# A change to a kernel

A Trainium2 kernel in raw Bass. Each change is traced through the code before it is run; then its result is given, and at the end why.

## The inputs

From the reference program:

~~~python
kernel_name = 'mk_conv_preact_d2_conv_nhwc32_b144b7'
_drawn_inputs = setup_inputs
def setup_inputs(seed: int = 0):
    np.random.seed(seed)
    _w = jnp.asarray
    def _rec_inputs():
        import jax
        import jax.numpy as jnp
        _gk = jax.random.key(seed)
        x = -7.109e-05 + 0.9999 * jax.random.normal(jax.random.fold_in(_gk, 1), (8, 512, 512, 32), jnp.float32)
        return x
    x = _rec_inputs()
    def _L0_conv_setup():
        import jax, jax.numpy as jnp
        import numpy as np
        B, H, Wd, C = (8, 512, 512, 32)
        MODES = 32
        key = jax.random.key(seed)
        k1, k2 = jax.random.split(key)
        x = jax.random.normal(k1, (B, H, Wd, C), dtype=jnp.float32)
        scale = (2.0 / (C + C)) ** 0.5
        W = jax.random.normal(k2, (MODES, MODES, C, C), dtype=jnp.float32) * scale
        return {'x': x, 'W': W}
    _L0_conv_all = _L0_conv_setup()
    _L0_conv_in = {k: v for k, v in _L0_conv_all.items() if k in ('W', )}
    del _L0_conv_all
    def _L1_conv_setup():
        import jax, jax.numpy as jnp
        import numpy as np
        from jax import lax
        EPSILON = 1e-06
        def _sobel_kernels(channels, dtype):
            kx = np.array([[1, 0, -1], [2, 0, -2], [1, 0, -1]], np.float32) / 4.0
            ky = np.array([[1, 2, 1], [0, 0, 0], [-1, -2, -1]], np.float32) / 4.0
            kx = jnp.asarray(np.tile(kx[:, :, None, None], [1, 1, 1, channels]), dtype)
            ky = jnp.asarray(np.tile(ky[:, :, None, None], [1, 1, 1, channels]), dtype)
            return (kx, ky)
        def _avg_pool3_same(x):
            dims, strides = ((1, 3, 3, 1), (1, 1, 1, 1))
            sums = lax.reduce_window(x, jnp.array(0, x.dtype), lax.add, dims, strides, 'SAME')
            ones = jnp.ones((1, x.shape[1], x.shape[2], 1), x.dtype)
            counts = lax.reduce_window(ones, jnp.array(0, x.dtype), lax.add, dims, strides, 'SAME')
            return sums / counts
        def _depthwise3(x, kernel):
            c = x.shape[-1]
            return lax.conv_general_dilated(x, kernel, window_strides=(1, 1), padding='SAME', dimension_numbers=('NHWC', 'HWIO', 'NHWC'), feature_group_count=c)
        key = jax.random.key(seed)
        x = jax.random.normal(key, (8, 512, 512, 32), dtype=jnp.float32)
        return {'x': x}
    _L1_conv_all = _L1_conv_setup()
    _L1_conv_in = {k: v for k, v in _L1_conv_all.items() if k in ()}
    del _L1_conv_all
    return {
        "x": x,
        "L0_conv_W": _L0_conv_in["W"],
    }
def setup_inputs(seed=0):
    import zlib
    import numpy as np
    out = dict(_drawn_inputs(seed))
    spreads = {}
    factors = {}
    for name, (base, spread) in spreads.items():
        noise = np.random.default_rng([zlib.crc32(name.encode()), seed]).standard_normal(out[name].shape)
        drawn = base * np.exp(spread * noise) if base else spread * noise
        out[name] = jnp.asarray(drawn.astype(out[name].dtype))
    for name, factor in factors.items():
        out[name] = (out[name] * factor).astype(out[name].dtype)
    return out
~~~

## The kernel

This version passes the check below. Parts that the changes do not touch are left out, as marked.

~~~python
from contextlib import ExitStack
import numpy as np
import concourse.bass as bass
from concourse import mybir
F32 = mybir.dt.float32
F32R = mybir.dt.float32r
ALU = mybir.AluOpType
ACT = mybir.ActivationFunctionType
AX = mybir.AxisListType
B, H, W, C = 8, 512, 512, 32
N = 512
MODES = 32
GROUP = 2
GROUPS = C // GROUP
BG = B * GROUPS
P = 128
RI = 2 * MODES
EPS_GN = 1e-5
EPS_GRAD = 1e-6
CG = 2
CH = C // CG
HG = GROUPS // CG
PH = 4
ROWS = P // PH
UP = W // PH
UG = UP + 2
SPAN = UG * GROUP
RB = 2
VALID = ROWS - 4
BLOCKS = (H - 8) // VALID
TILES = BLOCKS // RB
STRIP = 8
STRIP0 = H - STRIP
TURNS = CG * B
STEPS = TILES * HG
XSLOTS = 3
SIDE = P // 2
CW = 64
CHUNKS = W // CW
HB = H // P
XRING = 4
STREAMS = 2
SUB = CW // STREAMS
WPARTS = W // STREAMS // P
ZRING = 4
def tables():
    k = np.arange(MODES)
    ang = 2 * np.pi * np.outer(np.arange(N), k) / N
    cos, sin = np.cos(ang), np.sin(ang)
    fh = np.concatenate([cos, -sin], 1).reshape(HB, P, RI).transpose(1, 0, 2)
    at = np.arange(W)
    column = PH * (at % UP) + at // UP
    fw = np.stack([np.concatenate([cos, -sin], 1), np.concatenate([sin, cos], 1)], 1)[column]
# ... lines 54 to 56 left out
    rows = np.concatenate([cos * alpha, sin * alpha], 1).T / N
# ... lines 58 to 61 left out
    ew[:, 0, UP + 1] = 0.5 * (rows[:, -1] + rows[:, -2])
    ew[:, 1, UP + 1] = -(1.5 * rows[:, -1] + 0.5 * rows[:, -2])
    ew = np.tile(ew.reshape(RI, PH * UG), (2, 1))
    both = np.tile(np.concatenate([cos, -sin], 1).T / N, (2, 1))
    eh = np.concatenate([both[:, VALID * i:VALID * i + ROWS] for i in range(BLOCKS)] + [both[:, STRIP0:]] * (ROWS // STRIP), 1)
    pool = sum(np.eye(H, k=d) for d in (-1, 0, 1))
    pool[0] *= 1.5
# ... lines 69 to 72 left out
    hm = np.zeros((P, 3, 2, 2, P))
# ... lines 74 to 97 left out
def spectral_gradient_kernel(nc, x, w_modes, tab, out, od, strip_y):
    ctx = ExitStack()
    with ctx:
        def sb(name, shape, dt=F32, at=ctx):
            return at.enter_context(nc.sbuf_tensor(name, shape, dt))
        def ps(name, shape, at):
            return at.enter_context(nc.psum_tensor(name, shape, F32))
        def sem(name):
            return ctx.enter_context(nc.semaphore(name))
# ... lines 107 to 109 left out
        hmat = sb("hmat", [P, 3, 2, 2, P], F32R)
# ... lines 111 to 116 left out
        spectra = ExitStack()
        with spectra:
# ... lines 119 to 123 left out
            owner = sb("owner_t", [P, RB, B], at=spectra)
            ws_t = sb("ws_t", [RI, 2, P], at=spectra)
            wt = sb("wt", [P, MODES // 4, MODES, C], at=spectra)
            xs = sb("xs", [RI, B, C, MODES], at=spectra)
            ag = sb("ag", [P, B, GROUPS, 2], at=spectra)
            forward_pass(nc, sb, ps, sem, x, w_modes, tab, fh_t, fw_t, ident, ones, onerow, owner, ws_t, wt, xs, ag, eps_t)
            modes_pass(nc, sb, ps, sem, od, tab, ident, ones, onerow, owner, ws_t, wt, xs, ag, ew_hi, ew_lo,
                       eh_t, hmat, ghost_t, mean1, gscale, strip_mean, strip_scale)
        gradient_pass(nc, sb, ps, sem, x, out, od, strip_y, ew_hi, ew_lo, eh_t, hmat, ghost_t, mean1,
                      gscale, strip_mean, strip_scale, eps_t)
def need(engine, semaphore, count):
    if not (isinstance(count, int) and count <= 0):
        engine.wait_ge(semaphore, count)
def alone(engine, passed):
    engine.sem_inc(passed, 1)
def rolled(engine, count, body):
    body(0)
    with engine.Fori(1, count) as i:
        body(i)
def forward_pass(nc, sb, ps, sem, x, w_modes, tab, fh_t, fw_t, ident, ones, onerow, owner, ws_t, wt, xs, ag, eps_t):
    with ExitStack() as fwd:
# ... lines 145 to 151 left out
        xps = ps("xps", [RI, C * MODES], fwd)
# ... lines 153 to 157 left out
        modes_done, modes_used = sem("modes_done"), sem("modes_used")
        half_merged, passed = sem("half_merged"), sem("forward_passed")
# ... lines 160 to 163 left out
        TP = 512 // P
        PARTS = WPARTS * CH // TP
        with nc.Block() as block:
            @block.sync
            def _(sp):
                for t, name in loads:
                    sp.dma_start(t[:], tab[name]).then_inc(tables_in, 16)
                def image(b):
                    for k in range(CG):
                        for i in range(CHUNKS):
                            need(sp, z_done, (b * CG + k) * CHUNKS + i + 1 - XRING)
                            need(sp, chunk_counted, (b * CG + k) * CHUNKS + i + 1 - XRING)
                            sp.dma_start(xa[:, i % XRING], x_v[k * B + b, :, :, i * CW * CH:(i + 1) * CW * CH]
                                         ).then_inc(loaded[i % XRING], 16)
                rolled(sp, B, image)
            @block.gpsimd
            def _(pool):
                nc.gpsimd.memset(eps_t[:], EPS_GRAD)
                for r in range(4):
                    for s in range(MODES // 4):
                        pool.dma_start(wt[r * C:(r + 1) * C, s], w_v[r, :, s]).then_inc(weights_in, 16)
                pool.wait_ge(weights_in, 16 * MODES)
            @block.tensor
            def _(pe):
                pe.wait_ge(tables_in, 16 * len(loads))
                def image(b):
                    for k in range(CG):
                        blk = b * CG + k
                        for j in range(CHUNKS):
                            chunk = blk * CHUNKS + j
                            pe.wait_ge(loaded[j % XRING], 16 * (blk * (CHUNKS // XRING) + j // XRING + 1))
                            need(pe, z_used, chunk - ZRING + 1)
                            alone(pe, passed)
                            for t in range(HB):
                                for h in range(STREAMS):
                                    last = nc.tensor.matmul(
                                        zps[j % ZRING][h * RI:(h + 1) * RI], fh_t[:, t],
                                        xa[:, j % XRING, t, h * 512:(h + 1) * 512],
                                        start=(t == 0), stop=(t == HB - 1))
                            last.then_inc(z_done, 1)
                        pe.wait_ge(z_used, (blk + 1) * CHUNKS)
                        for o in range(PARTS):
                            need(pe, t_used, blk * PARTS + o - 1)
                            alone(pe, passed)
                            for c in range(TP):
                                part, ch = (o * TP + c) // CH, (o * TP + c) % CH
                                last = nc.tensor.transpose(tps[o % 2][:, c * P:(c + 1) * P],
                                                           zs[:, k, part * P:(part + 1) * P, ch], ident[:])
                            last.then_inc(t_done, 1)
                        if k == 0:
                            need(pe, modes_used, b)
                        for part in range(WPARTS):
                            pe.wait_ge(t_used, blk * PARTS + (part + 1) * (PARTS // WPARTS))
                            for h in range(STREAMS):
                                for ri in range(2):
                                    first, final = (part, h, ri) == (0, 0, 0), (part, h, ri) == (WPARTS - 1, STREAMS - 1, 1)
                                    last = nc.tensor.matmul(
                                        xps[:, k * 512:(k + 1) * 512], fw_t[:, part, h, ri],
                                        zt[:, part * CH:(part + 1) * CH, h, ri * MODES:(ri + 1) * MODES],
                                        start=first, stop=final)
                        last.then_inc(modes_done, 1)
                rolled(pe, B, image)
            @block.scalar
            def _(act):
                def image(b):
                    for k in range(CG):
                        blk = b * CG + k
                        for j in range(CHUNKS):
                            act.wait_ge(z_done, blk * CHUNKS + j + 1)
                            need(act, modes_done, blk - 1)
                            nc.scalar.activation(zs[:, k, j * SUB:(j + 1) * SUB], zps[j % ZRING][:],
                                                 ACT.Copy).then_inc(z_used, 1)
                        for o in range(PARTS):
                            act.wait_ge(t_done, blk * PARTS + o + 1)
                            need(act, modes_done, blk)
                            nc.scalar.activation(zt[:, o * TP:(o + 1) * TP], tps[o % 2][:],
                                                 ACT.Copy).then_inc(t_used, 1)
                    act.wait_ge(modes_done, (b + 1) * CG)
                    alone(act, passed)
                    nc.scalar.activation(xs[:, b], xps[:], ACT.Copy).then_inc(modes_used, 1)
                rolled(act, B, image)
            @block.vector
            def _(dve):
                def image(b):
                    for k in range(CG):
                        blk = b * CG + k
                        for i in range(CHUNKS):
                            dve.wait_ge(loaded[i % XRING], 16 * (blk * (CHUNKS // XRING) + i // XRING + 1))
                            if i == 0:
                                need(dve, half_merged, blk - 1)
                            v = xa[:, i % XRING].rearrange("p t (w c) -> p t w c", c=CH)
                            for g in range(HG):
                                last = nc.vector.bn_stats(bn[:, k, g, i], v[:, :, :, GROUP * g:GROUP * (g + 1)])
                            last.then_inc(chunk_counted, 1)
                        dve.wait_ge(chunk_counted, (blk + 1) * CHUNKS)
                        alone(dve, passed)
                        for g in range(HG):
                            last = nc.vector.bn_aggr(merged[:, k, g], bn[:, k, g])
                        last.then_inc(half_merged, 1)
                        dve.wait_ge(half_merged, blk + 1)
                        nc.vector.tensor_copy(ag[:, b, k * HG:(k + 1) * HG], merged[:, k])
                rolled(dve, B, image)
def modes_pass(nc, sb, ps, sem, od, tab, ident, ones, onerow, owner, ws_t, wt, xs, ag, ew_hi, ew_lo,
               eh_t, hmat, ghost_t, mean1, gscale, strip_mean, strip_scale):
    with ExitStack() as mod:
        split = sb("split", [P, B, C, 2, MODES], F32R, at=mod)
        mx = sb("mx", [RI, B, 2, 4, C], at=mod)
        prod = sb("prod", [RI, 2, B, C, 4], at=mod)
        part_sum = sb("part_sum", [RI, 2, BG], at=mod)
        sxy = sb("sxy", [RI, 2, BG], at=mod)
        dc = sb("dc", [1, B, C], at=mod)
        dc_parts = sb("dc_parts", [1, 2, B, C], F32R, at=mod)
        r0c = sb("r0c", [RI, B, C], at=mod)
        sx = sb("sx", [RI, B, 4, C], at=mod)
        xt = sb("xt", [P, MODES, B, 4], at=mod)
        wst = sb("wst", [P, MODES, C], at=mod)
        os = sb("os", [P, B * 4, MODES], at=mod)
        m0 = sb("m0", [P, BG], at=mod)
        v0 = sb("v0", [P, BG], at=mod)
        v1 = sb("v1", [P, BG], at=mod)
# ... lines 284 to 286 left out
        tmp = sb("tmp", [P, BG], at=mod)
        my = sb("my", [1, BG], at=mod)
        ew_raw = sb("ew_raw", [P, PH * UG], at=mod)
        hm_raw = sb("hm_raw", [P, 3, 2, 2, P], at=mod)
        small = ps("small", [P, 512], mod)
        ops = ps("ops", [P, 4, 512], mod)
        ops_t = [ps(f"ops_t{i}", [RI, 512], mod) for i in range(2)]
        link, part_link = sem("dve_link"), sem("part_link")
        sums_in, sums = sem("sums_in"), sem("sums")
        roots_in, roots = sem("roots_in"), sem("roots")
        raw_in, tables_hi = sem("raw_in"), sem("tables_hi")
        sx_done, wst_done, xt_ps, xt_done = sem("sx_done"), sem("wst_done"), sem("xt_ps"), sem("xt_done")
        mixed, os_done = sem("mixed"), sem("os_done")
        back, back_used = sem("back"), sem("back_used")
        modes_hi, modes_lo, mx_used = sem("modes_hi"), sem("modes_lo"), sem("mx_used")
        patched, stored = sem("modes_patched"), sem("modes_stored")
        passed = sem("modes_passed")
        TB = 4
        PARTS = MODES // 4
        def parts(engine, part):
            part(0)
            with engine.Fori(1, PARTS - 1) as s:
                part(s)
            part(PARTS - 1, last=True)
        def of_part(t, s):
            return t.rearrange("r b c (a e) -> r b a c e", a=4)[:, :, :, :, s]
        with nc.Block() as block:
            @block.vector
            def _(dve):
                V = nc.vector
                count = [0]
                def then(ins):
                    count[0] += 1
                    ins.then_inc(link, 1)
                    dve.wait_ge(link, count[0])
                def inverse_root(out, var, step):
                    dve.wait_ge(roots, step)
                    then(V.reciprocal(inv[:], root[:]))
                    then(V.tensor_tensor(tmp[:], inv[:], inv[:], ALU.mult))
                    then(V.tensor_tensor(tmp[:], tmp[:], var[:], ALU.mult))
                    then(V.tensor_scalar(tmp[:], tmp[:], -0.5, 1.5, ALU.mult, ALU.add))
                    then(V.tensor_tensor(out[:], inv[:], tmp[:], ALU.mult))
                V.tensor_copy(wst[:], wt[:, 0]).then_inc(wst_done, 1)
                dve.wait_ge(sums, 1)
                then(V.tensor_copy(m0[:], small[:, 0:BG]))
                agv = ag[:].rearrange("p b g s -> p (b g) s")
                then(V.tensor_tensor(tmp[:], agv[:, :, 0], m0[:], ALU.subtract))
                then(V.tensor_tensor(tmp[:], tmp[:], tmp[:], ALU.mult))
                V.tensor_tensor(v1[:], tmp[:], agv[:, :, 1], ALU.add).then_inc(sums_in, 1)
                dve.wait_ge(sums, 2)
                V.tensor_scalar(v0[:], small[:, 0:BG], EPS_GN, None, ALU.add).then_inc(roots_in, 1)
                inverse_root(r0, v0, 1)
                x0 = xs[0:1].rearrange("r b (g s) p -> r (b g) s p", s=GROUP)[:, :, :, 0]
                V.scalar_tensor_tensor(x0, m0[0:1, :, None].to_broadcast([1, BG, GROUP]), -float(H * W), x0,
                                       ALU.mult, ALU.add)
                then(V.tensor_copy(r0c[:].rearrange("r b (g s) -> r (b g) s", s=GROUP),
                                   r0[0:RI, :, None].to_broadcast([RI, BG, GROUP])))
                def scaled(s):
                    V.tensor_tensor(sx[:], of_part(xs[:], s), r0c[:, :, None, :].to_broadcast([RI, B, 4, C]),
                                    ALU.mult).then_inc(sx_done, 1)
                scaled(0)
                dve.wait_ge(tables_hi, 1)
                V.tensor_tensor(ew_lo[:], ew_raw[:], ew_hi[:].bitcast(F32), ALU.subtract)
                def part(s, last=False):
                    if not last:
                        dve.wait_ge(xt_ps, s + 1)
                        scaled(s + 1)
                        dve.wait_ge(mixed, s + 1)
                        alone(dve, passed)
                        V.tensor_copy(wst[:], wt[:, s + 1]).then_inc(wst_done, 1)
                    for v in range(2):
                        dve.wait_ge(modes_hi, 2 * s + v + 1)
                        alone(dve, passed)
                        ins = V.tensor_tensor(of_part(split[RI:P, :, :, v], s), mx[:, :, v],
                                              of_part(split[0:RI, :, :, v], s).bitcast(F32), ALU.subtract)
                    ins.then_inc(modes_lo, 1)
                    def then_part(step, ins):
                        ins.then_inc(part_link, 1)
                        dve.wait_ge(part_link, s * 2 + step)
                    y = mx[:, :, 0]
                    V.tensor_tensor(prod[:, 0].rearrange("r b c a -> r b a c"), y, of_part(xs[:], s), ALU.mult)
                    then_part(1, V.tensor_tensor(prod[:, 1].rearrange("r b c a -> r b a c"), y, y, ALU.mult))
                    if isinstance(s, int) and s == 0:
                        V.tensor_copy(dc[:], mx[0:1, :, 0, 0, :])
                        for row in (0, MODES):
                            for i in range(2):
                                ins = V.memset(prod[row:row + 1, i, :, :, 0], 0.0)
                        then(ins)
                    sums_of = prod[:].rearrange("r i b (g s) a -> r (i b g) (s a)", s=GROUP)
                    dst = sxy if isinstance(s, int) and s == 0 else part_sum
                    then_part(2, V.tensor_reduce(dst[:].rearrange("r i g -> r (i g)"), sums_of, axis=AX.X, op=ALU.add))
                    if dst is part_sum:
                        V.tensor_tensor(sxy[:], sxy[:], part_sum[:], ALU.add).then_inc(mx_used, 1)
                    else:
                        dve.sem_inc(mx_used, 1)
                    dve.wait_ge(mx_used, s + 1)
                parts(dve, part)
                V.tensor_reduce(my[:], dc[:].rearrange("r b (g s) -> r (b g) s", s=GROUP), axis=AX.X, op=ALU.add
                                ).then_inc(sums_in, 1)
                dve.wait_ge(sums, 4)
                then(V.tensor_tensor(tmp[:], v0[:], small[:, 0:BG], ALU.add))
                V.tensor_scalar(v1[:], tmp[:], EPS_GN, None, ALU.max).then_inc(roots_in, 1)
                then(V.tensor_tensor(mean1[:], m0[:], ops[:, 0, 0:BG], ALU.add))
                dcv = dc[:].rearrange("r b (g s) -> r (b g) s", s=GROUP)
                then(V.scalar_tensor_tensor(dcv, mean1[0:1, :, None].to_broadcast([1, BG, GROUP]), -float(H * W), dcv,
                                            ALU.mult, ALU.add))
                then(V.tensor_copy(dc_parts[:, 0], dc[:]))
                V.tensor_tensor(dc_parts[:, 1], dc[:], dc_parts[:, 0].bitcast(F32), ALU.subtract).then_inc(patched, 1)
                inverse_root(r0, v1, 2)
                then(V.tensor_tensor(tmp[:], r0[:], r0[:], ALU.mult))
# ... lines 397 to 404 left out
            def _(act):
                A = nc.scalar
                act.wait_ge(roots_in, 1)
                A.activation(root[:], v0[:], ACT.Sqrt).then_inc(roots, 1)
                act.wait_ge(raw_in, 16 * 4)
                A.activation(ew_hi[:], ew_raw[:], ACT.Copy).then_inc(tables_hi, 1)
                A.activation(hmat[:], hm_raw[:], ACT.Copy)
                def transposed(s):
                    act.wait_ge(xt_ps, s + 1)
                    xp = small[:].rearrange("p (b r q) -> p r q b", b=B, r=2)
                    for v, (r, scale) in enumerate([(0, 1.0), (1, -1.0), (1, 1.0), (0, 1.0)]):
                        last = A.activation(xt[:, :, :, v], xp[:, r], ACT.Copy, scale=scale)
                    last.then_inc(xt_done, 1)
                transposed(0)
                def part(s, last=False):
                    act.wait_ge(mixed, s + 1)
                    need(act, back, s * TB)
                    A.activation(os[:].rearrange("p v (k q) -> p k q v", k=4),
                                 ops[:, :, 0:256].rearrange("p k (q v) -> p k q v", v=32), ACT.Copy).then_inc(os_done, 1)
                    if not last:
                        transposed(s + 1)
                    need(act, mx_used, s)
                    flat = mx[:].rearrange("r b v a d -> r (b v a d)")
                    for i in range(TB):
                        act.wait_ge(back, s * TB + i + 1)
                        A.activation(flat[:, i * 512:(i + 1) * 512], ops_t[i % 2][:], ACT.Copy).then_inc(back_used, 1)
                    act.wait_ge(back_used, (s + 1) * TB)
                    alone(act, passed)
                    for v in range(2):
                        A.activation(of_part(split[0:RI, :, :, v], s), mx[:, :, v], ACT.Copy).then_inc(modes_hi, 1)
                parts(act, part)
                act.wait_ge(roots_in, 2)
                A.activation(root[:], v1[:], ACT.Sqrt).then_inc(roots, 1)
            @block.tensor
            def _(pe):
                T = nc.tensor
                agv = ag[:].rearrange("p b g s -> p (b g) s")
                T.matmul(small[:, 0:BG], ones[:], agv[:, :, 0], start=True, stop=True).then_inc(sums, 1)
                pe.wait_ge(sums_in, 1)
                T.matmul(small[:, 0:BG], ones[:], v1[:], start=True, stop=True).then_inc(sums, 1)
                pe.wait_ge(roots_in, 1)
                def transposes(s):
                    pe.wait_ge(sx_done, s + 1)
                    need(pe, xt_done, s)
                    alone(pe, passed)
                    for b in range(B):
                        last = T.transpose(small[:, b * RI:(b + 1) * RI],
                                           sx[:, b].rearrange("r a c -> r (a c)"), ident[0:RI, 0:RI])
                    last.then_inc(xt_ps, 1)
                transposes(0)
                def part(s, last=False):
                    pe.wait_ge(xt_done, s + 1)
                    pe.wait_ge(wst_done, s + 1)
                    need(pe, os_done, s)
                    alone(pe, passed)
                    for turn in range(4):
                        for q in range(MODES // 4):
                            for a in range(4):
                                k = (turn + a) % 4
                                rows = slice(C * a, C * (a + 1))
                                ins = T.matmul(
                                    ops[rows, k, q * 32:(q + 1) * 32], wst[rows, k * (MODES // 4) + q],
                                    xt[rows, k * (MODES // 4) + q].rearrange("c b v -> c (b v)"),
                                    start=True, stop=True)
                    ins.then_inc(mixed, 1)
                    if not last:
                        transposes(s + 1)
                    pe.wait_ge(os_done, s + 1)
                    for i in range(TB):
                        need(pe, back_used, s * TB + i - 1)
                        alone(pe, passed)
                        for k in range(4):
                            b, v = 2 * i + k // 2, k % 2
                            ins = T.transpose(
                                ops_t[i % 2][:, k * P:(k + 1) * P],
                                os[:, 4 * b + 2 * v:4 * b + 2 * v + 2].rearrange("p r q -> p (r q)"), ident[:])
                        ins.then_inc(back, 1)
                parts(pe, part)
                pe.wait_ge(sums_in, 2)
                T.matmul(small[:, 0:BG], ws_t[:, 0], sxy[:, 0], start=True, stop=False)
                T.matmul(small[:, 0:BG], ws_t[:, 1], sxy[:, 1], start=False, stop=True).then_inc(sums, 1)
                T.matmul(ops[:, 0, 0:BG], onerow[:], my[:], start=True, stop=True).then_inc(sums, 1)
            @block.sync
            def _(sp):
                for t, name in ((eh_t, "eh"), (ew_raw, "ew"), (hm_raw, "hm"), (ghost_t, "ghost")):
                    sp.dma_start(t[:], tab[name]).then_inc(raw_in, 16)
                sp.wait_ge(modes_lo, PARTS)
                for b in range(B):
                    sp.dma_start(od[b], split[:, b].rearrange("r d v p -> r (d v p)").bitcast(F32)).then_inc(stored, 16)
                sp.wait_ge(stored, 16 * B)
                sp.wait_ge(patched, 1)
                modes = od.rearrange("b r (c v p) -> r b c v p", v=2, c=C)
                for part in range(2):
                    sp.dma_start(modes[part * RI:part * RI + 1, :, :, 0, 0], dc_parts[:, part].bitcast(F32),
                                 allow_slow_non_contiguous=True).then_inc(stored, 16)
                sp.wait_ge(stored, 16 * (B + 2))
def gradient_pass(nc, sb, ps, sem, x, out, od, strip_y, ew_hi, ew_lo, eh_t, hmat, ghost_t, mean1,
                  gscale, strip_mean, strip_scale, eps_t):
    LAG_HI, LAG_LO, LAG_FIRST, LAG_SECOND, LAG_SQ, LAG_SUM, LAG_MAG, LAG_OUT = 1, 1, 2, 3, 3, 4, 5, 5
    PARTS = 3
    STAGES = 2
    HALF_G = 2 * UG
    with ExitStack() as gr:
# ... lines 508 to 532 left out
        passed = sem("gradient_passed")
        def turns(engine, turn):
            turn(0, 0)
            with engine.Fori(0, (TURNS - 2) // 2) as i:
# ... lines 537 to 558 left out
        def tail(lag):
            return [Step(TURNS, 0, CG, j, lag) for j in range(lag)]
# ... lines 561 to 571 left out
        def g_channel(parity, c):
            return g_t[:, parity, c // GROUP, :, :, c % GROUP]
        def g_columns(rows, parity, g, e):
            return g_t[rows, parity, g].rearrange("p h v c -> p (h v c)")[:, e * SPAN:(e + 1) * SPAN]
        def x_of(s, columns=slice(0, UG)):
            return xb[:, s.slot, :, columns, s.channels]
        def wide(t):
            return t.rearrange("p r (u c) -> p r u c", c=GROUP)
# ... lines 580 to 587 left out
        with nc.Block() as block:
            @block.sync
            def _(sp):
                def load(n, k, columns=range(PH)):
                    for e in columns:
                        for r in range(RB):
# ... lines 594 to 614 left out
                def store(n, k, e):
# ... lines 616 to 618 left out
                    if k == 0:
                        sp.dma_start(out[n, 0:2, e, :].rearrange("h (u c) -> h u c", c=CH),
                                     xb[e * ROWS:e * ROWS + 2, slot, 0, 1:1 + UP, :]).then_inc(x_out[e], 16)
                    sp.dma_start(dst, xb[first:first + VALID, slot, :, 1:1 + UP, :]).then_inc(x_out[e], 16)
                def turn(n, last=False):
                    for k in range(TILES):
                        sp.wait_ge(out_done, n * STEPS + (k + 1) * HG)
# ... lines 626 to 650 left out
                for cg in range(CG):
                    sp.wait_ge(out_done, TURNS * STEPS + (cg + 1) * HG)
                    for b in range(B):
                        for e in range(PH):
                            rows, r = of_strip(b, e, 2)
                            sp.dma_start(out[cg * B + b, STRIP0 + 2:, e, :].rearrange("h (u c) -> h u c", c=CH),
                                         xb[rows, cg, r, 1:1 + UP, :]).then_inc(x_out[e], 16)
                for e in range(PH):
                    sp.wait_ge(x_out[e], stores(TURNS - 1, TILES - 1) + 16 * B * CG)
            @block.gpsimd
            def _(pool):
                for slot in range(XSLOTS):
                    for column in (0, UG - 1):
                        nc.gpsimd.memset(xb[:, slot, :, column, :], 0.0).then_inc(cleared, 1)
                for two in range(2):
                    nc.gpsimd.memset(mag[:, two, 0, UP * GROUP:], 0.0).then_inc(cleared, 1)
                def fetch(m, c):
                    src = od[m % B].rearrange("(t r) (d v) -> r t d v", t=2, d=C)[:, :, bass.ds(m // B % CG * CH + c, 1), :]
                    for half in range(2):
                        pool.dma_start(raw[half * SIDE:(half + 1) * SIDE, c % STAGES],
                                       src.rearrange("r t d v -> r (t d) v")).then_inc(staged[c % STAGES], 16)
                def twice(n, c):
                    pool.wait_ge(staged[c % STAGES], 2 * 16 * (n * (CH // STAGES) + c // STAGES + 1))
                    pool.wait_ge(g_ps, 2 * ((n + 1) * CH + c + 1 - STAGES))
                    alone(pool, passed)
                    nc.gpsimd.tensor_copy(stage[:, c % STAGES],
                                          raw[:, c % STAGES, :, None, :].to_broadcast([P, 2, 2, 2 * MODES])).then_inc(doubled, 1)
                    pool.wait_ge(doubled, n * CH + c + 1)
                    alone(pool, passed)
                for c in range(STAGES):
                    fetch(1, c)
                def put_aside(n, pair):
                    pool.wait_ge(strip_copied, n * (HG // 2) + pair + 1)
                    for e in range(PH):
                        pool.dma_start(strip_y[n // (ROWS // STRIP), e, n % (ROWS // STRIP), :, 2 * pair:2 * pair + 2],
                                       aside[e * ROWS:e * ROWS + STRIP, 2 * pair:2 * pair + 2]).then_inc(strip_out, 16)
                def turn(n, parity):
                    if isinstance(n, int) and n == TURNS:
                        return
                    for c in range(CH):
                        following = c + STAGES
                        if isinstance(n, int) and n + 1 >= TURNS:
                            continue
                        twice(n, c)
                        fetch(n + 1 + following // CH, following % CH)
                    for pair in range(HG // 2):
                        put_aside(n, pair)
                turns(pool, turn)
                for slot in range(STAGES):
                    pool.wait_ge(staged[slot], 2 * 16 * ((TURNS - 1) * (CH // STAGES) + 1))
            @block.tensor
            def _(pe):
                T = nc.tensor
# ... lines 704 to 818 left out
            def _(act):
                A = nc.scalar
# ... lines 821 to 892 left out
            def _(dve):
                V = nc.vector
# ... lines 895 to 949 left out
def kernel(x, L0_conv_W):
# ... lines 951 to 953 left out
    tab = tables()
# ... lines 955 to 957 left out
    aps = {n: nc.dram_tensor(n, a.shape, mybir.dt.from_np(a.dtype), kind="ExternalInput").ap()
           for n, a in arrays.items()}
    out = nc.dram_tensor("out_dram", (TURNS, H, PH, UP * CH), F32, kind="ExternalOutput").ap()
    od = nc.dram_tensor("mixed_modes", (B, P, 2 * C * MODES), F32, kind="Internal").ap()
    strip_y = nc.dram_tensor("strip_y", (TURNS * STRIP // ROWS, PH, ROWS // STRIP, STRIP, HG, SPAN), F32, kind="Internal").ap()
# ... lines 963 to 967 left out
~~~

## The check

Each version is built for the chip and then run in the instruction-level simulator with its race detector on. The run must end, and the outputs must be finite and agree with the reference within bounds. A version can fail by a data race, a semaphore race, a deadlock, NaN or inf, wrong values, a read of memory that it has not written, or a refusal by the build. The simulator fills memory that was never written with NaN and refuses most reads of bytes that still belong to an earlier tile.

## Change 1, to the kernel above

~~~diff
--- before.py
+++ after.py
@@ -47,7 +47,8 @@
     k = np.arange(MODES)
     ang = 2 * np.pi * np.outer(np.arange(N), k) / N
     cos, sin = np.cos(ang), np.sin(ang)
-    fh = np.concatenate([cos, -sin], 1).reshape(HB, P, RI).transpose(1, 0, 2)
+    order = k.reshape(4, MODES // 4).T.reshape(-1)
+    fh = np.concatenate([cos[:, order], -sin[:, order]], 1).reshape(HB, P, RI).transpose(1, 0, 2)
     at = np.arange(W)
     column = PH * (at % UP) + at // UP
     fw = np.stack([np.concatenate([cos, -sin], 1), np.concatenate([sin, cos], 1)], 1)[column]
@@ -62,7 +63,7 @@
     ew[:, 0, UP + 1] = 0.5 * (rows[:, -1] + rows[:, -2])
     ew[:, 1, UP + 1] = -(1.5 * rows[:, -1] + 0.5 * rows[:, -2])
     ew = np.tile(ew.reshape(RI, PH * UG), (2, 1))
-    both = np.tile(np.concatenate([cos, -sin], 1).T / N, (2, 1))
+    both = np.tile(np.concatenate([cos[:, order], -sin[:, order]], 1).T / N, (2, 1))
     eh = np.concatenate([both[:, VALID * i:VALID * i + ROWS] for i in range(BLOCKS)] + [both[:, STRIP0:]] * (ROWS // STRIP), 1)
     pool = sum(np.eye(H, k=d) for d in (-1, 0, 1))
     pool[0] *= 1.5
@@ -124,7 +125,7 @@
             owner = sb("owner_t", [P, RB, B], at=spectra)
             ws_t = sb("ws_t", [RI, 2, P], at=spectra)
             wt = sb("wt", [P, MODES // 4, MODES, C], at=spectra)
-            xs = sb("xs", [RI, B, C, MODES], at=spectra)
+            xs = sb("xs", [RI, B, MODES, C], at=spectra)
             ag = sb("ag", [P, B, GROUPS, 2], at=spectra)
             forward_pass(nc, sb, ps, sem, x, w_modes, tab, fh_t, fw_t, ident, ones, onerow, owner, ws_t, wt, xs, ag, eps_t)
             modes_pass(nc, sb, ps, sem, od, tab, ident, ones, onerow, owner, ws_t, wt, xs, ag, ew_hi, ew_lo,
@@ -240,7 +241,7 @@
                                                  ACT.Copy).then_inc(t_used, 1)
                     act.wait_ge(modes_done, (b + 1) * CG)
                     alone(act, passed)
-                    nc.scalar.activation(xs[:, b], xps[:], ACT.Copy).then_inc(modes_used, 1)
+                    nc.scalar.activation(xs[:, b], xps[:].rearrange("r (c p) -> r p c", p=MODES), ACT.Copy).then_inc(modes_used, 1)
                 rolled(act, B, image)
             @block.vector
             def _(dve):
@@ -267,16 +268,15 @@
                eh_t, hmat, ghost_t, mean1, gscale, strip_mean, strip_scale):
     with ExitStack() as mod:
         split = sb("split", [P, B, C, 2, MODES], F32R, at=mod)
-        mx = sb("mx", [RI, B, 2, 4, C], at=mod)
-        prod = sb("prod", [RI, 2, B, C, 4], at=mod)
-        part_sum = sb("part_sum", [RI, 2, BG], at=mod)
+        mx = sb("mx", [RI, 2, B, 2, 4 * C], at=mod)
+        prod = sb("prod", [RI, B, 4 * C], at=mod)
+        total = sb("total", [RI, 2, B, 4 * C], at=mod)
         sxy = sb("sxy", [RI, 2, BG], at=mod)
         dc = sb("dc", [1, B, C], at=mod)
         dc_parts = sb("dc_parts", [1, 2, B, C], F32R, at=mod)
         r0c = sb("r0c", [RI, B, C], at=mod)
         sx = sb("sx", [RI, B, 4, C], at=mod)
-        xt = sb("xt", [P, MODES, B, 4], at=mod)
-        wst = sb("wst", [P, MODES, C], at=mod)
+        xt = sb("xt", [P, 2, MODES, B, 4], at=mod)
         os = sb("os", [P, B * 4, MODES], at=mod)
         m0 = sb("m0", [P, BG], at=mod)
         v0 = sb("v0", [P, BG], at=mod)
@@ -287,15 +287,15 @@
         tmp = sb("tmp", [P, BG], at=mod)
         my = sb("my", [1, BG], at=mod)
         ew_raw = sb("ew_raw", [P, PH * UG], at=mod)
-        hm_raw = sb("hm_raw", [P, 3, 2, 2, P], at=mod)
-        small = ps("small", [P, 512], mod)
+        hm_raw = split[:].rearrange("p b c v m -> p (b c v m)").bitcast(F32)[:, 0:12 * P]
+        small = [ps(f"small{i}", [P, 512], mod) for i in range(2)]
         ops = ps("ops", [P, 4, 512], mod)
         ops_t = [ps(f"ops_t{i}", [RI, 512], mod) for i in range(2)]
         link, part_link = sem("dve_link"), sem("part_link")
         sums_in, sums = sem("sums_in"), sem("sums")
         roots_in, roots = sem("roots_in"), sem("roots")
         raw_in, tables_hi = sem("raw_in"), sem("tables_hi")
-        sx_done, wst_done, xt_ps, xt_done = sem("sx_done"), sem("wst_done"), sem("xt_ps"), sem("xt_done")
+        sx_done, xt_ps, xt_done = sem("sx_done"), sem("xt_ps"), sem("xt_done")
         mixed, os_done = sem("mixed"), sem("os_done")
         back, back_used = sem("back"), sem("back_used")
         modes_hi, modes_lo, mx_used = sem("modes_hi"), sem("modes_lo"), sem("mx_used")
@@ -303,13 +303,12 @@
         passed = sem("modes_passed")
         TB = 4
         PARTS = MODES // 4
-        def parts(engine, part):
-            part(0)
-            with engine.Fori(1, PARTS - 1) as s:
-                part(s)
-            part(PARTS - 1, last=True)
         def of_part(t, s):
-            return t.rearrange("r b c (a e) -> r b a c e", a=4)[:, :, :, :, s]
+            return t[:, :, 4 * s:4 * s + 4, :]
+        def mixed_of(s, v):
+            return mx[:, s % 2, :, v].rearrange("r b (a c) -> r b c a", a=4)
+        def of_modes(rows, s, v):
+            return split[rows, :, :, v, 4 * s:4 * s + 4]
         with nc.Block() as block:
             @block.vector
             def _(dve):
@@ -326,65 +325,69 @@
                     then(V.tensor_tensor(tmp[:], tmp[:], var[:], ALU.mult))
                     then(V.tensor_scalar(tmp[:], tmp[:], -0.5, 1.5, ALU.mult, ALU.add))
                     then(V.tensor_tensor(out[:], inv[:], tmp[:], ALU.mult))
-                V.tensor_copy(wst[:], wt[:, 0]).then_inc(wst_done, 1)
                 dve.wait_ge(sums, 1)
-                then(V.tensor_copy(m0[:], small[:, 0:BG]))
+                then(V.tensor_copy(m0[:], small[0][:, 0:BG]))
                 agv = ag[:].rearrange("p b g s -> p (b g) s")
                 then(V.tensor_tensor(tmp[:], agv[:, :, 0], m0[:], ALU.subtract))
                 then(V.tensor_tensor(tmp[:], tmp[:], tmp[:], ALU.mult))
                 V.tensor_tensor(v1[:], tmp[:], agv[:, :, 1], ALU.add).then_inc(sums_in, 1)
                 dve.wait_ge(sums, 2)
-                V.tensor_scalar(v0[:], small[:, 0:BG], EPS_GN, None, ALU.add).then_inc(roots_in, 1)
+                V.tensor_scalar(v0[:], small[0][:, 0:BG], EPS_GN, None, ALU.add).then_inc(roots_in, 1)
                 inverse_root(r0, v0, 1)
-                x0 = xs[0:1].rearrange("r b (g s) p -> r (b g) s p", s=GROUP)[:, :, :, 0]
-                V.scalar_tensor_tensor(x0, m0[0:1, :, None].to_broadcast([1, BG, GROUP]), -float(H * W), x0,
-                                       ALU.mult, ALU.add)
+                x0 = xs[0:1, :, 0, :].rearrange("r b (g s) -> r b g s", s=GROUP)
+                for b in range(B):
+                    own = m0[0:1, b * GROUPS:(b + 1) * GROUPS, None].to_broadcast([1, GROUPS, GROUP])
+                    V.scalar_tensor_tensor(x0[:, b], own, -float(H * W), x0[:, b], ALU.mult, ALU.add)
                 then(V.tensor_copy(r0c[:].rearrange("r b (g s) -> r (b g) s", s=GROUP),
                                    r0[0:RI, :, None].to_broadcast([RI, BG, GROUP])))
                 def scaled(s):
+                    if s > 0:
+                        dve.wait_ge(xt_ps, s)
                     V.tensor_tensor(sx[:], of_part(xs[:], s), r0c[:, :, None, :].to_broadcast([RI, B, 4, C]),
                                     ALU.mult).then_inc(sx_done, 1)
                 scaled(0)
+                scaled(1)
                 dve.wait_ge(tables_hi, 1)
                 V.tensor_tensor(ew_lo[:], ew_raw[:], ew_hi[:].bitcast(F32), ALU.subtract)
-                def part(s, last=False):
-                    if not last:
-                        dve.wait_ge(xt_ps, s + 1)
-                        scaled(s + 1)
-                        dve.wait_ge(mixed, s + 1)
-                        alone(dve, passed)
-                        V.tensor_copy(wst[:], wt[:, s + 1]).then_inc(wst_done, 1)
+                def then_part(ins):
+                    ins.then_inc(part_link, 1)
+                    part_count[0] += 1
+                    dve.wait_ge(part_link, part_count[0])
+                part_count = [0]
+                for s in range(PARTS):
+                    if s + 2 < PARTS:
+                        scaled(s + 2)
                     for v in range(2):
                         dve.wait_ge(modes_hi, 2 * s + v + 1)
-                        alone(dve, passed)
-                        ins = V.tensor_tensor(of_part(split[RI:P, :, :, v], s), mx[:, :, v],
-                                              of_part(split[0:RI, :, :, v], s).bitcast(F32), ALU.subtract)
+                        ins = V.tensor_tensor(of_modes(slice(RI, P), s, v), mixed_of(s, v),
+                                              of_modes(slice(0, RI), s, v).bitcast(F32), ALU.subtract)
                     ins.then_inc(modes_lo, 1)
-                    def then_part(step, ins):
-                        ins.then_inc(part_link, 1)
-                        dve.wait_ge(part_link, s * 2 + step)
-                    y = mx[:, :, 0]
-                    V.tensor_tensor(prod[:, 0].rearrange("r b c a -> r b a c"), y, of_part(xs[:], s), ALU.mult)
-                    then_part(1, V.tensor_tensor(prod[:, 1].rearrange("r b c a -> r b a c"), y, y, ALU.mult))
-                    if isinstance(s, int) and s == 0:
-                        V.tensor_copy(dc[:], mx[0:1, :, 0, 0, :])
+                    y = mx[:, s % 2, :, 0]
+                    for i, other in enumerate((of_part(xs[:], s).rearrange("r b a c -> r b (a c)"), y)):
+                        if s == 0:
+                            last = V.tensor_tensor(total[:, i], y, other, ALU.mult)
+                            continue
+                        then_part(V.tensor_tensor(prod[:], y, other, ALU.mult))
+                        last = V.tensor_tensor(total[:, i], total[:, i], prod[:], ALU.add)
+                    last.then_inc(mx_used, 1)
+                    dve.wait_ge(mx_used, s + 1)
+                    if s == 0:
+                        V.tensor_copy(dc[:], mx[0:1, 0, :, 0, 0:C])
                         for row in (0, MODES):
                             for i in range(2):
-                                ins = V.memset(prod[row:row + 1, i, :, :, 0], 0.0)
-                        then(ins)
-                    sums_of = prod[:].rearrange("r i b (g s) a -> r (i b g) (s a)", s=GROUP)
-                    dst = sxy if isinstance(s, int) and s == 0 else part_sum
-                    then_part(2, V.tensor_reduce(dst[:].rearrange("r i g -> r (i g)"), sums_of, axis=AX.X, op=ALU.add))
-                    if dst is part_sum:
-                        V.tensor_tensor(sxy[:], sxy[:], part_sum[:], ALU.add).then_inc(mx_used, 1)
-                    else:
-                        dve.sem_inc(mx_used, 1)
-                    dve.wait_ge(mx_used, s + 1)
-                parts(dve, part)
+                                ins = V.memset(total[row:row + 1, i, :, 0:C], 0.0)
+                        then_part(ins)
+                half, quarter = prod[:, :, 0:2 * C], prod[:, :, 2 * C:3 * C]
+                for i in range(2):
+                    then_part(V.tensor_tensor(half, total[:, i, :, 0:2 * C], total[:, i, :, 2 * C:], ALU.add))
+                    then_part(V.tensor_tensor(quarter, half[:, :, 0:C], half[:, :, C:], ALU.add))
+                    last = V.tensor_reduce(sxy[:, i].rearrange("r (b g) -> r b g", b=B),
+                                           quarter.rearrange("r b (g s) -> r b g s", s=GROUP), axis=AX.X, op=ALU.add)
+                    then_part(last)
                 V.tensor_reduce(my[:], dc[:].rearrange("r b (g s) -> r (b g) s", s=GROUP), axis=AX.X, op=ALU.add
                                 ).then_inc(sums_in, 1)
                 dve.wait_ge(sums, 4)
-                then(V.tensor_tensor(tmp[:], v0[:], small[:, 0:BG], ALU.add))
+                then(V.tensor_tensor(tmp[:], v0[:], small[0][:, 0:BG], ALU.add))
                 V.tensor_scalar(v1[:], tmp[:], EPS_GN, None, ALU.max).then_inc(roots_in, 1)
                 then(V.tensor_tensor(mean1[:], m0[:], ops[:, 0, 0:BG], ALU.add))
                 dcv = dc[:].rearrange("r b (g s) -> r (b g) s", s=GROUP)
@@ -408,86 +411,97 @@
                 A.activation(root[:], v0[:], ACT.Sqrt).then_inc(roots, 1)
                 act.wait_ge(raw_in, 16 * 4)
                 A.activation(ew_hi[:], ew_raw[:], ACT.Copy).then_inc(tables_hi, 1)
-                A.activation(hmat[:], hm_raw[:], ACT.Copy)
+                A.activation(hmat[:], hm_raw.rearrange("p (v d n m) -> p v d n m", v=3, d=2, n=2), ACT.Copy)
                 def transposed(s):
                     act.wait_ge(xt_ps, s + 1)
-                    xp = small[:].rearrange("p (b r q) -> p r q b", b=B, r=2)
+                    if s > 1:
+                        act.wait_ge(mixed, s - 1)
+                    xp = small[s % 2][:].rearrange("p (b r q) -> p r q b", b=B, r=2)
                     for v, (r, scale) in enumerate([(0, 1.0), (1, -1.0), (1, 1.0), (0, 1.0)]):
-                        last = A.activation(xt[:, :, :, v], xp[:, r], ACT.Copy, scale=scale)
+                        last = A.activation(xt[:, s % 2, :, :, v], xp[:, r], ACT.Copy, scale=scale)
                     last.then_inc(xt_done, 1)
-                transposed(0)
-                def part(s, last=False):
+                def columns(s):
+                    if s > 0:
+                        act.wait_ge(back, s * TB)
                     act.wait_ge(mixed, s + 1)
-                    need(act, back, s * TB)
                     A.activation(os[:].rearrange("p v (k q) -> p k q v", k=4),
                                  ops[:, :, 0:256].rearrange("p k (q v) -> p k q v", v=32), ACT.Copy).then_inc(os_done, 1)
-                    if not last:
-                        transposed(s + 1)
-                    need(act, mx_used, s)
-                    flat = mx[:].rearrange("r b v a d -> r (b v a d)")
+                def results(s):
+                    if s > 1:
+                        act.wait_ge(mx_used, s - 1)
+                        act.wait_ge(modes_lo, s - 1)
+                    flat = mx[:, s % 2].rearrange("r b v c -> r (b v c)")
                     for i in range(TB):
                         act.wait_ge(back, s * TB + i + 1)
                         A.activation(flat[:, i * 512:(i + 1) * 512], ops_t[i % 2][:], ACT.Copy).then_inc(back_used, 1)
                     act.wait_ge(back_used, (s + 1) * TB)
-                    alone(act, passed)
                     for v in range(2):
-                        A.activation(of_part(split[0:RI, :, :, v], s), mx[:, :, v], ACT.Copy).then_inc(modes_hi, 1)
-                parts(act, part)
+                        A.activation(of_modes(slice(0, RI), s, v), mixed_of(s, v), ACT.Copy).then_inc(modes_hi, 1)
+                for i in range(PARTS + 2):
+                    if i < PARTS:
+                        transposed(i)
+                    if i >= 2:
+                        results(i - 2)
+                    if 1 <= i <= PARTS:
+                        columns(i - 1)
                 act.wait_ge(roots_in, 2)
                 A.activation(root[:], v1[:], ACT.Sqrt).then_inc(roots, 1)
             @block.tensor
             def _(pe):
                 T = nc.tensor
                 agv = ag[:].rearrange("p b g s -> p (b g) s")
-                T.matmul(small[:, 0:BG], ones[:], agv[:, :, 0], start=True, stop=True).then_inc(sums, 1)
+                T.matmul(small[0][:, 0:BG], ones[:], agv[:, :, 0], start=True, stop=True).then_inc(sums, 1)
                 pe.wait_ge(sums_in, 1)
-                T.matmul(small[:, 0:BG], ones[:], v1[:], start=True, stop=True).then_inc(sums, 1)
+                T.matmul(small[0][:, 0:BG], ones[:], v1[:], start=True, stop=True).then_inc(sums, 1)
                 pe.wait_ge(roots_in, 1)
                 def transposes(s):
                     pe.wait_ge(sx_done, s + 1)
-                    need(pe, xt_done, s)
-                    alone(pe, passed)
+                    if s > 1:
+                        pe.wait_ge(xt_done, s - 1)
                     for b in range(B):
-                        last = T.transpose(small[:, b * RI:(b + 1) * RI],
+                        last = T.transpose(small[s % 2][:, b * RI:(b + 1) * RI],
                                            sx[:, b].rearrange("r a c -> r (a c)"), ident[0:RI, 0:RI])
                     last.then_inc(xt_ps, 1)
-                transposes(0)
-                def part(s, last=False):
+                def mix(s):
                     pe.wait_ge(xt_done, s + 1)
-                    pe.wait_ge(wst_done, s + 1)
-                    need(pe, os_done, s)
-                    alone(pe, passed)
+                    if s > 0:
+                        pe.wait_ge(os_done, s)
                     for turn in range(4):
                         for q in range(MODES // 4):
                             for a in range(4):
                                 k = (turn + a) % 4
                                 rows = slice(C * a, C * (a + 1))
                                 ins = T.matmul(
-                                    ops[rows, k, q * 32:(q + 1) * 32], wst[rows, k * (MODES // 4) + q],
-                                    xt[rows, k * (MODES // 4) + q].rearrange("c b v -> c (b v)"),
+                                    ops[rows, k, q * 32:(q + 1) * 32], wt[rows, s, k * (MODES // 4) + q],
+                                    xt[rows, s % 2, k * (MODES // 4) + q].rearrange("c b v -> c (b v)"),
                                     start=True, stop=True)
                     ins.then_inc(mixed, 1)
-                    if not last:
-                        transposes(s + 1)
+                def back_to_rows(s):
                     pe.wait_ge(os_done, s + 1)
                     for i in range(TB):
-                        need(pe, back_used, s * TB + i - 1)
-                        alone(pe, passed)
+                        if s * TB + i > 1:
+                            pe.wait_ge(back_used, s * TB + i - 1)
                         for k in range(4):
                             b, v = 2 * i + k // 2, k % 2
                             ins = T.transpose(
                                 ops_t[i % 2][:, k * P:(k + 1) * P],
                                 os[:, 4 * b + 2 * v:4 * b + 2 * v + 2].rearrange("p r q -> p (r q)"), ident[:])
                         ins.then_inc(back, 1)
-                parts(pe, part)
+                for i in range(PARTS + 2):
+                    if i < PARTS:
+                        transposes(i)
+                    if i >= 2:
+                        back_to_rows(i - 2)
+                    if 1 <= i <= PARTS:
+                        mix(i - 1)
                 pe.wait_ge(sums_in, 2)
-                T.matmul(small[:, 0:BG], ws_t[:, 0], sxy[:, 0], start=True, stop=False)
-                T.matmul(small[:, 0:BG], ws_t[:, 1], sxy[:, 1], start=False, stop=True).then_inc(sums, 1)
+                T.matmul(small[0][:, 0:BG], ws_t[:, 0], sxy[:, 0], start=True, stop=False)
+                T.matmul(small[0][:, 0:BG], ws_t[:, 1], sxy[:, 1], start=False, stop=True).then_inc(sums, 1)
                 T.matmul(ops[:, 0, 0:BG], onerow[:], my[:], start=True, stop=True).then_inc(sums, 1)
             @block.sync
             def _(sp):
                 for t, name in ((eh_t, "eh"), (ew_raw, "ew"), (hm_raw, "hm"), (ghost_t, "ghost")):
-                    sp.dma_start(t[:], tab[name]).then_inc(raw_in, 16)
+                    sp.dma_start(t if name == "hm" else t[:], tab[name].rearrange("p v d n m -> p (v d n m)") if name == "hm" else tab[name]).then_inc(raw_in, 16)
                 sp.wait_ge(modes_lo, PARTS)
                 for b in range(B):
                     sp.dma_start(od[b], split[:, b].rearrange("r d v p -> r (d v p)").bitcast(F32)).then_inc(stored, 16)
~~~

### Trace

1. The diff in order.
 - `tables`: `order` permutes the columns of `fh` and the rows of `eh`.
 - `xs` becomes `[RI, B, MODES, C]`, and the forward evacuation transposes `(c p)` to `p c`.
 - `mx` and `xt` get two slots. `prod` halves, `total` is new, and `part_sum` and `wst` go. `hm_raw` becomes a view of `split`, and `small` becomes two banks.
 - `wst_done` goes and `Fori` becomes unrolled Python.
 - Vector: `scaled` runs two parts ahead, and sums accumulate in `total` with a folded reduction at the end.
 - Scalar and tensor: skewed stages over `range(PARTS + 2)`, with changed waits on `mixed`, `back`, `mx_used`, `modes_lo`, `xt_done`, `os_done` and `back_used`.
 - Sync: the `hm` load goes to the view.

2. Mode order. `k.reshape(4, 8).T.reshape(-1)` puts mode 8a+s at position 4s+a. The old `of_part` took `(a e)` at e = s, thus modes 8a+s for a = 0..3. The new one takes positions 4s..4s+3, the same four in the same a order. `fh` modes reach the free axis of `xps` through `zt[..., ri * MODES:...]`, so `xs` holds permuted H modes. `split` is written at 4s..4s+3 and `both` is permuted alike. Mode 0 stays at position 0, which `x0`, the dc patch and `total[row:row + 1, i, :, 0:C]` use. Lines 54 to 61 are partly left out; the visible W tables keep `cos`.

3. Shapes. `xps` is (c p) = 32×32, and the rearranged read matches `xs[:, b]`. `ops_t` column block k is (b, v) = (2i + k//2, k%2). `flat` of one `mx` slot has 2048 columns in (b v c) order, so chunk i of 512 holds exactly those four blocks. `mixed_of` gives [64, 8, 32, 4], and so does `of_modes`. `wt[rows, s, k*8+q]` is what `wst` copied. Each operand keeps at most three free dims.

4. Weights. Is `wt` loaded before the PE reads it directly? `pool.wait_ge(weights_in, 16 * MODES)` sits in the earlier block, and the removed copy `V.tensor_copy(wst[:], wt[:, 0])` needed the same data with no further wait. The block's end covers both readers.

5. Space. PSUM: `small` 2 banks, `ops` 4, `ops_t` 2, exactly 8; the forward tensors close with `fwd`. SBUF change per partition: mx +8192, prod −4096, total +8192, part_sum −1024, xt +4096, wst −4096, hm_raw −6144, a net of +5120.
 The `mod` total is 65536 (split) + 16384 + 4096 + 8192 + 1024 + 1024 + 2048 + 1024 + 4096 + 8192 + 4096 + 4096 (eight 512-byte tiles) + 2080 = 121888, taking lines 284 to 286 as the three tiles named `r0`, `inv`, `root`.
 Outside: wt and xs 65536, ag 1024, ws_t 1024, owner 64, hmat 6144, ew pair 4160, eh 2432, and about 5632 for the transform tables, ident, ones, onerow, mean1 and gscale at inferred shapes. That makes about 207904 of the roughly 212992 usable that the Trainium skill's SBUF page gives. `ghost_t` and the strip tiles are not visible, so a small risk remains.

6. `hm_raw` over `split`. The DMA writes floats 0..1535 on all partitions. ACT waits `raw_in` 64 and reads them into `hmat`. Its own first write of `split` comes after `results(0)`. DVE writes `split[RI:P]` only after `modes_hi`, incremented by a later ACT instruction; the skill's PSUM page calls the ACT queue strict FIFO. All of `split` is then rewritten before the store waits for `modes_lo` 8, which follows `modes_hi` 16.

7. First trips. DVE issues scaled(0), then scaled(1) after `xt_ps` 1, so `sx` is read before it is overwritten. PE: transposes(0), transposes(1), mix(0), transposes(2), back_to_rows(0), mix(1). transposes(2) waits `xt_done` 1, so small[0] was read. small[0]'s earlier statistics reads precede `roots_in` 1. ACT: transposed(0), transposed(1), columns(0), transposed(2) after `mixed` 1 (xt slot 0 free), results(0), columns(1) after `back` 4 and `mixed` 2.

8. Can this stall? transposes(3) needs scaled(3), at DVE s=1, after `modes_hi` 2 from results(0); PE issued back_to_rows(0) already and ACT runs results(0) before transposed(3). In the middle, transposes(5) needs scaled(5) at s=3, hence `modes_hi` 6 from results(2) at ACT trip 4; its `back` 12 comes from PE trip 4. At the end, back_to_rows(7) needs `os_done` 8 from columns(7) at ACT trip 8, and results(7) needs `back` 32, `mx_used` 6, `modes_lo` 6. No cycle appears.

9. `mx` slot reuse. `last.then_inc(mx_used, 1)` at s=0 comes before `V.tensor_copy(dc[:], mx[0:1, 0, :, 0, 0:C])`. results(2) rewrites slot 0 after `mx_used` 1 and `modes_lo` 1, so could it overtake the dc read? Those two waits do not cover it. ACT, however, runs `transposed(4)` before `results(2)`. That waits `xt_ps` 5, so transposes(4), so `sx_done` 5, so scaled(4) at DVE s=2. DVE reaches it only after s=0's `then_part(ins)` on the memsets behind the dc copy. The chain orders the read.

10. Vector dependencies. For s ≥ 1, `then_part` finishes `prod` before the add reads it. The second product overwrites `prod` after the first add read it; this is write-after-read, and the skill's VectorE page says the next op does not start until the pipe empties. `total` is re-read only after `mx_used` s+1, and the memsets are linked. In the fold, half, quarter and reduce are each linked; quarter lies at columns 64..95, clear of half's 0..63. Adding the four a blocks, then channel pairs, gives the earlier sums.

11. Bank reuse. mix(s) waits `os_done` s, so `ops` was read. Transpose i waits `back_used` 4s+i−1, so its `ops_t` bank was evacuated. The last small[0] matmul follows `xt_done` 8, and the `ops` matmul follows `os_done` 8. ACT reading one `small` bank while PE fills the other touches different banks.

12. Each semaphore raised by compute instructions counts increments of one engine in fixed order: `modes_hi` only ACT, `part_link` and `mx_used` only DVE. `passed` is no longer waited on anywhere shown.

13. Weighing: no fault was followed through. The riskiest access is the dc read behind `mx_used`, closed by `act.wait_ge(xt_ps, s + 1)` in `transposed(4)`. The unseen tile sizes leave a lesser doubt about space. The forecast is a pass.

Verdict before the run: it passes the check (chance of passing: 84 in 100).

### Result

The version failed with a data race.

~~~text
RaceCondition: Single-core race (core 0)
WRITE(prod) without proper synchronization with prior op READ(prod) which is DVE instruction #1205, but this WRITE is only synchronized with DVE instructions through #1204.
Prior Instruction I-1661 : DVE TensorTensor wait:S[part_link]>=2 out=[dt.float32@total_set:[[2048, 64], [1, 1024]]] in=[dt.float32@total_set:[[2048, 64], [1, 1024]], dt.float32@prod_set:[[1024, 64], [1, 1024]]] op=AluOpType.add 
Current Instruction I-1662 : DVE TensorTensor out=[dt.float32@prod_set:[[1024, 64], [1, 1024]]] in=[dt.float32@mx_set+2048:[[4096, 64], [256, 8], [1, 128]], dt.float32@mx_set+2048:[[4096, 64], [256, 8], [1, 128]]] op=AluOpType.mult  update:S[part_link]++1
~~~

## Trying a fix

The message pairs two vector instructions: the prior `total` add, issued after `part_link` >= 2 and reading `prod`, is #1205; the current multiply of `mx` by itself rewrites `prod`, ordered only through #1204. The memsets at s = 0 bring `part_link` to 1 and the first product of s = 1 brings it to 2; offset 2048 is `mx` slot 1. So this is s = 1: add of i = 0, then product of i = 1. The change set it off by giving both products one `prod` and leaving the add unlinked. Step 10 saw the overwrite but took queue order for a completion. A repair must complete the first add before the second product; one link does this without another buffer. The second add is already covered by the `mx_used` wait, and the fold's three operations are linked.

~~~diff
--- before.py
+++ after.py
@@ -370,4 +370,6 @@
                         then_part(V.tensor_tensor(prod[:], y, other, ALU.mult))
                         last = V.tensor_tensor(total[:, i], total[:, i], prod[:], ALU.add)
+                        if i == 0:
+                            then_part(last)
                     last.then_inc(mx_used, 1)
                     dve.wait_ge(mx_used, s + 1)
~~~

The first add now increments `part_link` and the vector engine waits for it before `prod` is rewritten, in each part from 1 to 7. `part_count` follows the extra increments, only this engine uses the semaphore, and no other engine's wait changes, so no cycle or space is added. The second add keeps its `mx_used` increment. What remains is a fault in later parts or in the fold that the early stop hid; the slot and bank reuse recounts cleanly. Chance of passing: 88 in 100.

The patched version passed the check.

The run confirms the added order: with the i = 0 add linked, no further race shows in the later parts or in the fold. It was not run on a chip. The patch cures the fault. It gives up issuing the second product without a wait behind the first add, in parts 1 to 7. A second half of `prod`, 4096 bytes per partition, would be another place to mend; no run tested that. So the link is one repair, and not, as the text before the run has it, what every repair must do.

## Why change 1 failed

The rule comes from the message: in this check, a write over bytes that an earlier instruction of the same Vector queue reads needs a proven completion of that read. Before the change, `prod` had a half for each product, and `then_part(2, ...)` waited in each part for the reduce, their last reader.

Harm on a chip is unclear: the stale data that the skill's VectorE page measures comes from a read after a write, while this pair is a write after a read.

The trace in hindsight. Step 10 named the very pair and closed it: "this is write-after-read, and the skill's VectorE page says the next op does not start until the pipe empties". That page calls the DRAIN a start-to-start gap and not a data-visibility fence. It adds that a next op that is not held starts earlier; by its model two ops starting in the same quadrants need not be held.

The printed code showed the gap: the i = 0 add carries no increment, while the product before it goes through `then_part`.

Step 12's "no longer waited on" is loose: no printed line of the earlier version waited on `passed` either. Step 6 places ACT's first write of `split` after `results(0)`; the code has it in the last loop of `results(0)`, behind the `back_used` wait, and its order still holds. The space sum in step 5 recounts correctly.

To carry over. When a two-half scratch buffer becomes one buffer that the Vector engine rewrites within a loop, check that the next write is ordered behind the completion of the buffer's last reader, by a wait or an explicit drain, and not only behind the increment of its writer. Do not take Vector queue order or the DRAIN for that wait.
